# A change to a kernel

A Trainium2 kernel in raw Bass. Each change is traced through the code before it is run; then its result is given, and at the end why.

## The kernel

This version passes the check below. Parts that the changes do not touch are left out, as marked.

~~~python
import concourse.bass as bass
from concourse import mybir
from contextlib import ExitStack
P = 128
class Steps:
    def __init__(self, engine, sem):
        self.engine, self.sem, self.value, self.offset = engine, sem, 0, 0
    def mark(self, instruction):
        self.value += 1
        instruction.then_inc(self.sem, 1)
    def wait(self):
        self.engine.wait_ge(self.sem, self.value + self.offset)
    def done(self, instruction):
        self.mark(instruction)
        self.wait()
    def enter(self, index, per_turn):
        self.begun, self.per_turn, self.offset = self.value, per_turn, index * per_turn
    def leave(self, turns):
        assert self.value == self.begun + self.per_turn, self.value - self.begun
        self.value, self.offset = self.begun + turns * self.per_turn, 0
def gnn_moe_kernel(nc, x, src, dst, edge_weight, W, bias, W_gat, att_src, att_dst, b_gat,
                   ln_gamma, ln_beta, W1, b1, W2, b2, edge_index, out):
    F32, I32, F16, BF16 = mybir.dt.float32, mybir.dt.int32, mybir.dt.float16, mybir.dt.bfloat16
    ALU, ACT, AX = mybir.AluOpType, mybir.ActivationFunctionType, mybir.AxisListType.X
    ds = bass.ds
    N, D = x.shape
    KD = D // P
    NT = -(-N // P)
    N_LAST = N - (NT - 1) * P
    NP_ = NT * P
    E1 = src.shape[0]
    HALF = 13
    G = 2 * HALF
    NG = -(-E1 // (P * G))
    C1 = NG * G
    E1_LAST = E1 - (P - 1) * C1
    U = 8
    K1 = -(-((P * C1 + (P - 1) * NT) // P) // U) * U
    L = -(-(P * G + 2 * (P - 1) * NT) // P // 2) * 2
    EX, _, HID = W1.shape
# ... lines 41 to 43 left out
    ROW = CH + 2 * HEADS
    E2 = edge_index.shape[1]
    C2E = E2 // P
    C2 = NT + C2E
    U2 = 12
    T2 = -(-C2 // U2)
    C2T = T2 * U2
    CG = -(-C2T // NG)
    SUB = 4
    SUBS = U2 // SUB
    LOOPS = -(-NT // U2)
    COUNT_TURNS = 3
    RANK_0 = COUNT_TURNS
    PLACE_TURN = RANK_0 + T2
    MOVE_0 = PLACE_TURN + 1
    MARK_0 = MOVE_0 + T2
    SLOTS = 6
# ... lines 61 to 67 stand in the diff
    MIDDLE = float(NP_ // 2)
    NO_CHUNK = 4096.0
    BLK = 512
    TB = BLK // P
    NBLK = NT // TB
    assert NT == NBLK * TB + 1 and NP_ // 2 <= 2048
    ctx = ExitStack()
    with ctx:
        def sb(name, shape, dt=F32):
            return ctx.enter_context(nc.sbuf_tensor(name, shape, dt))
        def sem(name):
            return ctx.enter_context(nc.semaphore(name))
# ... lines 80 to 85 stand in the diff
        big_w = sb("big_w", [P, 2 * EX * KD * HID])
        big_h = sb("big_h", [P, 2 * KH * BLK])
        big_g = sb("big_g", [P, max(C2G * ROW, (C2T + 1) * NT)])
        big_y = sb("big_y", [P, 2 * TB * D])
        REGION = max(4 * K1 + 9 * C1, (4 * HEADS + 3) * C2)
        region = sb("region", [P, REGION])
        def part(place, start, shape, dt=F32):
            n = 1
            for s in shape:
                n *= s
            words = n if dt in (F32, I32) else -(-n // 2)
            assert start + words <= place.shape[1], (place.shape, start, shape)
            v = place[:, start:start + words]
            if dt is not F32:
                v = v.bitcast(dt)
            if len(shape) == 2:
                v = v.rearrange("p (a b) -> p a b", b=shape[1])
            elif len(shape) == 3:
                v = v.rearrange("p (a b c) -> p a b c", b=shape[1], c=shape[2])
            return v, start + words
        xT, _ = part(big_t, 0, [KD, NP_])
# ... lines 107 to 116 stand in the diff
        V20, _ = part(big_t, 0, [NS, C2])
        W1_sb, n_ = part(big_w, 0, [KD, EX, HID])
# ... lines 119 to 125 stand in the diff
        GT, _ = part(big_g, 0, [C2G, ROW])
        ochunk, n_ = part(big_g, 0, [2, HALF, L])
        pay_oh, n_ = part(big_g, n_, [2, HALF, 2 * L])
        PT, _ = part(big_g, 0, [C2T + 1, NT])
# ... lines 130 to 135 stand in the diff
        pack_i, n_ = part(region, n_, [K1], I32)
        n_sorting = n_
        lane1, n_ = part(region, n_, [C1])
        chunk1, n_ = part(region, n_, [C1])
        payload, n_ = part(region, n_, [2, C1])
        n_ranked = n_
        src1, n_ = part(region, n_, [C1], I32)
        dst1, n_ = part(region, n_, [C1], I32)
        tile1, n_ = part(region, n_, [C1])
# ... lines 145 to 151 stand in the diff
        lane2, n_ = part(region, n_, [C2T + LOOPS * U2])
        col2, n_ = part(region, n_, [C2T + LOOPS * U2])
        tmp2, n_ = part(region, n_, [C2T])
        tmp2i, n_ = part(region, n_, [C2T], I32)
        ad_e, n_ = part(region, 0, [HEADS, C2])
        e_e, n_ = part(region, n_, [HEADS, C2])
        f_e, n_ = part(region, n_, [HEADS, C2])
        s_e, n_ = part(region, n_, [HEADS, C2])
# ... lines 160 to 166 stand in the diff
        iota_k = sb("iota_k", [P, K1])
        iota_p = sb("iota_p", [P, 1])
        first_g, _ = part(big_h, 0, [NT, NG])
        bias_b = sb("bias_b", [P, D])
        w_sb = sb("w_sb", [P, KD, D])
# ... lines 172 to 175 left out
        b2_sb = sb("b2_sb", [EX, D])
# ... lines 177 to 179 left out
        eps_c = sb("eps_c", [P, 1])
        xn = sb("xn", [P, T5, D])
        xnT = sb("xnT", [P, T5, KD, P])
        bucket = sb("bucket", [P, 6, NT])
# ... lines 184 to 195 stand in the diff
        msgs, n_ = part(big_m, 0, [U, D])
        S1, _ = part(big_m, n_, [U, P])
        cnt = [part(big_m, i * NT * NG, [NT, NG])[0] for i in range(6)]
        cnt_i, _ = part(big_m, 6 * NT * NG, [NT, NG], I32)
        by_g = [part(big_y, i * NT * NG, [NG, NT])[0] for i in range(3)]
# ... lines 201 to 210 left out
        key_tile, _ = part(starts, 0, [C2], I32)
        node_sums, n_ = part(big_m, 0, [NT, NS])
        agg, n_ = part(big_m, n_, [NT, CH])
        agg2, n_gT = part(big_m, n_, [NT, CH])
        sc4 = sb("sc4", [P, EX, NT])
        gate = sb("gate", [P, EX, NT])
        rank4 = sb("rank4", [P, EX, NT])
        pair = sb("pair", [P, 6, NT])
# ... lines 219 to 235 stand in the diff
            cols_ready cols_T across_ready across_T exp_in exp_out
            sums_ready sums_sent var_c std_c wexp_in wexp_out
            gate_ready gate_T gate_T_copied gb_mm gb_used y_used out_ready out_sent""".split()
        S = {n: sem(n) for n in names}
        h_sent = [sem(f"h_sent{u}") for u in range(T5)]
# ... lines 241 to 246 stand in the diff
        @block.sync
        def _(sp):
            sp.wait_ge(S["pads_set"], 1)
            for place, array, landed in ((src1, src, "ld_src"), (dst1, dst, "ld_dst"),
                                         (payload[:, 0, :], edge_weight, "ld_wt")):
                sp.dma_start(place[0:P - 1, :], array[0:(P - 1) * C1].rearrange("(p c) -> p c", c=C1)).then_inc(S[landed], 16)
                sp.dma_start(place[P - 1:P, 0:E1_LAST], array[(P - 1) * C1:E1].rearrange("(p c) -> p c", p=1)).then_inc(S[landed], 16)
            sp.dma_start(xs[:, 0:NT - 1, :], x[0:(NT - 1) * P, :].rearrange("(t p) d -> p t d", p=P)).then_inc(S["ld_x"], 16)
            sp.dma_start(xs[0:N_LAST, NT - 1, :], x[(NT - 1) * P:N, :]).then_inc(S["ld_x"], 16)
            sp.dma_start(w_sb[:, :, :], W.rearrange("(k p) n -> p k n", p=P)).then_inc(S["ld_w"], 16)
            sp.dma_start(wgat_sb[:, :, :], W_gat.rearrange("(k p) n -> p k n", p=P)).then_inc(S["ld_w"], 16)
            sp.dma_start(bias_b[:, :], bias.unsqueeze(0).to_broadcast([P, D])).then_inc(S["ld_w"], 16)
            for i, v in enumerate((att_src, att_dst)):
                sp.dma_start(att_b[:, i, :], v.rearrange("h e -> (h e)").unsqueeze(0).to_broadcast([P, CH])).then_inc(S["ld_w"], 16)
            for i, v in enumerate((ln_gamma, ln_beta, b_gat)):
                sp.dma_start(gam_b[:, i, :], v.unsqueeze(0).to_broadcast([P, CH])).then_inc(S["ld_w"], 16)
            with nc.allow_non_contiguous_dma(reason="2048 bias words, once"):
                for e in range(EX):
                    sp.dma_start(b1_sb[:, e, :], b1[e, :].rearrange("(j p) -> p j", p=P)).then_inc(S["ld_w"], 16)
            sp.dma_start(b2_sb[:, :], b2).then_inc(S["ld_w"], 16)
            sp.dma_start(key2[:, NT:C2], edge_index[1, :].rearrange("(p c) -> p c", c=C2E)).then_inc(S["ld_keys"], 16)
            sp.dma_start(src2[:, NT:C2], edge_index[0, :].rearrange("(p c) -> p c", c=C2E)).then_inc(S["ld_keys"], 16)
            with sp.Fori(0, NT // T5) as i:
# ... lines 270 to 275 stand in the diff
                sp.dma_start(W2_sb[:, e, :, :], W2[e, :, :].rearrange("(k p) n -> p k n", p=P)).then_inc(S["ld_ffw"], 16)
            sp.wait_ge(S["table_ready"], 1)
            sp.dma_start(gat_dram.rearrange("(t p) r -> p t r", p=P), GT[:, 0:NT, :]).then_inc(S["table_sent"], 16)
            def store_y(tile0, tiles, e, nth):
                sp.wait_ge(S["y_ready"], nth)
                sp.dma_start(y_dram[ds(tile0 * P, tiles * P), e, :].rearrange("(t p) d -> p t d", p=P),
                             y_sb[:, e % 2, 0:tiles, :]).then_inc(y_stored[e % 2], 16)
            with sp.Fori(0, NBLK) as i:
# ... lines 284 to 287 left out
            sp.wait_ge(S["sums_ready"], 1)
            sp.dma_start(sums_dram.rearrange("(p c) s -> p (c s)", p=P), VS.rearrange("p c s -> p (c s)")).then_inc(S["sums_sent"], 16)
            for s in range(2):
                sp.wait_ge(y_stored[s], 16 * (EX // 2) * (NBLK + 1))
            sp.wait_ge(S["down_mm"], 2 * TB + EX * (NBLK * TB + 1))
            for t in range(NT):
                if t >= 3:
                    sp.wait_ge(S["y_used"], t - 2)
                sp.dma_start(y_in[:, t % 3, :, :], y_dram[t * P:(t + 1) * P, :, :]).then_inc(y_loaded[t % 3], 16)
                if t >= 3:
                    sp.wait_ge(S["out_ready"], t - 2)
                    sp.dma_start(out[(t - 3) * P:(t - 2) * P, :], xs[:, t - 3, :]).then_inc(S["out_sent"], 16)
            for t in range(NT - 3, NT):
                sp.wait_ge(S["out_ready"], t + 1)
                rows = P if t < NT - 1 else N_LAST
                sp.dma_start(out[t * P:t * P + rows, :], xs[0:rows, t, :]).then_inc(S["out_sent"], 16)
            sp.wait_ge(S["out_sent"], 16 * NT)
        @block.gpsimd
        def _(pool):
# ... lines 307 to 312 left out
            steps.mark(pool.memset(ident[:, :], 0.0))
            steps.mark(pool.memset(ones[:, :], 1.0))
            steps.mark(pool.memset(tri[:, :], 1.0))
# ... lines 316 to 318 left out
            for v, pattern, cm in ((iota16[:, :], [[1, 512]], 0), (iota_k[:, :], [[1, K1]], 0), (iota_p[:, :], [[0, 1]], 1)):
                steps.mark(pool.iota(v, pattern=pattern, base=0, channel_multiplier=cm, allow_small_or_imprecise_dtypes=True))
            steps.wait()
            steps.mark(pool.memset(first_g[:, :, 0:1], 0.0))
            steps.mark(pool.affine_select(out=ident[:, :], in_=ident[:, :], compare_op=ALU.not_equal, fill=1.0, base=0,
                                          pattern=[[-1, P]], channel_multiplier=1))
            steps.mark(pool.affine_select(out=tri[:, :], in_=tri[:, :], compare_op=ALU.is_gt, fill=0.0, base=0,
                                          pattern=[[1, P]], channel_multiplier=-1))
# ... lines 327 to 333 stand in the diff
            steps.mark(pool.memset(lo2, -1.0))
            steps.mark(pool.memset(hi2, -1.0))
# ... lines 336 to 344 stand in the diff
            for t in range(NT):
                steps.mark(pool.tensor_scalar(OH[:, :, t], hi2, float(t), None, ALU.is_equal))
            steps.wait()
            pool.nop().then_inc(S["tile_hots_ready"], 1)
            with pool.Fori(0, NG) as g:
                pool.wait_ge(S["hots_used"], g * 2 + 1)
                steps.enter(g, 1)
                steps.done(pool.tensor_copy(lane_now[:, :], lane1[:, ds(g * G, HALF)]))
                steps.leave(NG)
                pool.nop(nofuse=True)
                for c in range(HALF):
                    last = pool.tensor_scalar(olane1[:, 0, c, :], iota_k[:, 0:P], lane_now[:, c:c + 1], None, ALU.is_equal)
                last.then_inc(S["lane_hots_ready"], 1)
            pool.wait_ge(S["edges_ready"], 1)
            for u in range(T5):
                pool.wait_ge(h_sent[u], 16 * (NT // T5))
            def gather_turn(turn, side, slots, rows, numbers, table, free, copied, landed):
                pool.tensor_copy(idx_turn[:, side, 0:slots], numbers[:, ds(turn * slots, slots)]).then_inc(copied, 1)
                pool.wait_ge(copied, turn + 1)
                for u in range(slots):
                    pool.wait_ge(free, turn * slots + (u + 1))
                    pool.nop(nofuse=True)
                    pool.indirect_dma_start(rows[:, u, :], None, table,
                                            bass.IndirectOffsetOnAxis(ap=idx_turn[:, side, u:u + 1], axis=0)).then_inc(landed[u], 16)
# ... lines 369 to 375 left out
            pool.wait_ge(S["slots_free"], U + K1)
# ... lines 377 to 383 left out
        def ln_act(act, which):
            out_rows = (lambda i, u: h_out[:, u, :]) if which == "a" else (lambda i, u: GT[:, ds(i * T5 + u, 1), 0:CH])
            def copy(i, u):
# ... lines 387 to 389 left out
                nc.scalar.activation(xnT[:, u, :, :], view, ACT.Copy).then_inc(S[f"xnT_copied_{which}"], 1)
            def copy_whole(i, u):
                act.wait_ge(S[f"xnT_copied_{which}"], T5 + i * T5 + (u + 1))
                nc.scalar.activation(xT[:, :, ds((i * T5 + u) * P, P)], xnT[:, u, :, :], ACT.Copy).then_inc(S["xT_done"], 1)
            def take(i, u, first):
                act.wait_ge(S[f"proj_mm_{which}"], T5 + i * T5 + (u + 1))
                if which == "a" and not first:
                    act.wait_ge(h_sent[u], i * 16)
                width = D if which == "a" else CH
                nc.scalar.activation(out_rows(i, u), bank[5 + u % 3][:, 0:width], ACT.Copy).then_inc(S[f"proj_taken_{which}"], 1)
            def turn(i, first=False):
                for u in range(T5 + 1):
# ... lines 402 to 405 left out
                    if u:
                        take(i, u - 1, first)
            turn(0, True)
            with act.Fori(1, NT // T5) as i:
                turn(i)
        @block.scalar
        def _(act):
            act.nop().then_inc(S["xnT_copied_a"], T5)
            act.nop().then_inc(S["xnT_copied_b"], T5)
            act.nop().then_inc(S["proj_taken_a"], 2)
# ... lines 416 to 427 stand in the diff
                for u in range(CG):
                    last = nc.scalar.activation(ol1[:, u, :], iota16[:, 0:P], ACT.Square, scale=-1.0, bias=lo2[:, ds(g * CG + u, 1)])
                last.then_inc(S["squares_ready"], 1)
                act.wait_ge(S["squares_ready"], g + 1)
                nc.scalar.activation(ol1, ol1, ACT.Relu, scale=-2.0, bias=ones[:, 0:1]).then_inc(S["ol_ready"], 1)
                act.wait_ge(S["cnt_mm"], g + 2)
                nc.scalar.activation(CT[:, ds(g * CG, CG), :], bank[0][:, 0:CG * NT].rearrange("p (u t) -> p u t", u=CG),
                                     ACT.Copy).then_inc(S["cnt_copied"], 1)
                act.wait_ge(S["hots_used"], 2 + (g + 1) * 2)
                nc.scalar.activation(group_sb[:, :, :], bank[4][:, 0:2 * L].rearrange("p (v l) -> p v l", v=2),
                                     ACT.Copy).then_inc(S["group_copied"], 1)
                act.wait_ge(S["group_T_mm"], g + 1)
# ... lines 440 to 452 stand in the diff
                    for u in range(q * SUB, (q + 1) * SUB):
                        last = nc.scalar.activation(oval2[:, u, :], olane2[:, u, :], ACT.Copy, scale=val2[:, ds(i * U2 + u, 1)])
                    last.then_inc(S["perm_scaled"], 1)
            act.wait_ge(S["var_b"], 1)
            nc.scalar.activation(rstd[:, 1, :], rstd[:, 0, :], ACT.Sqrt).then_inc(S["std_b"], 1)
            ln_act(act, "b")
            def hidden(tokens, e, up_before, down_before):
                act.wait_ge(S["down_mm"], 2 * TB + down_before)
                for j in range(KH):
                    act.wait_ge(S["up_mm"], up_before + (j + 1))
                    nc.scalar.activation(h_ff[:, e % 2, j, 0:tokens], bank[j][:, 0:tokens], ACT.Gelu,
                                         bias=b1_sb[:, e, j:j + 1]).then_inc(S["up_free"], 1)
            def rows(tiles, e, down_before, stored_before):
                if stored_before is not None:
                    act.wait_ge(y_stored[e % 2], stored_before)
                for t in range(tiles):
                    act.wait_ge(S["down_mm"], 2 * TB + down_before + (t + 1))
                    nc.scalar.activation(y_sb[:, e % 2, t, :], bank[4 + t][:, 0:D], ACT.Copy).then_inc(S["down_taken"], 1)
                act.wait_ge(S["down_taken"], TB + down_before + tiles)
                act.nop().then_inc(S["y_ready"], 1)
            def block_act(i, first):
# ... lines 474 to 495 left out
        def ln_pe(pe, which):
            rhs = w_sb if which == "a" else wgat_sb
            width = D if which == "a" else CH
            def transpose(i, u):
                pe.wait_ge(S[f"xn_ready_{which}"], i * T5 + (u + 1))
                pe.wait_ge(S[f"xnT_copied_{which}"], i * T5 + (u + 1))
                for k in range(KD):
                    last = nc.tensor.transpose(bank[u][:, k * P:(k + 1) * P], xn[:, u, k * P:(k + 1) * P], ident[:, :])
                last.then_inc(S[f"xn_T_{which}"], 1)
# ... lines 505 to 511 left out
            with pe.Fori(0, NT // T5) as i:
# ... lines 513 to 519 left out
        def _(pe):
            pe.nop().then_inc(S["xn_T_a"], T5)
            pe.nop().then_inc(S["xn_T_b"], T5)
            pe.nop().then_inc(S["proj_mm_a"], T5)
            pe.nop().then_inc(S["proj_mm_b"], T5)
            pe.nop().then_inc(S["hots_used"], 2)
# ... lines 526 to 532 stand in the diff
            pe.wait_ge(S["counts_ready"], 1)
            flat = cnt[0][:, :, :].rearrange("p b g -> p (b g)")
            nc.tensor.matmul(bank[0][:, 0:NT * NG], tri[:, :], flat, start=True, stop=True)
            nc.tensor.matmul(bank[1][:, 0:NT * NG], ones[:, :], flat, start=True, stop=True).then_inc(S["counts_mm"], 1)
            pe.wait_ge(S["ends_ready"], 1)
            nc.tensor.matmul(bank[2][0:NT, 0:1], bucket[0:1, 3, :], ones[0:1, 0:1], start=True, stop=True).then_inc(S["ends_mm"], 1)
            pe.wait_ge(S["geq_ready"], 1)
# ... lines 540 to 548 stand in the diff
                for u in range(CG):
                    last = nc.tensor.matmul(bank[0][:, u * NT:(u + 1) * NT], ol1[:, u, :],
                                            OH[:, ds(g * CG + u, 1), :].rearrange("p a t -> p (a t)"), start=True, stop=True)
                last.then_inc(S["cnt_mm"], 1)
                pe.wait_ge(S["group_copied"], g + 1)
                pe.wait_ge(S["lane_hots_ready"], g + 1)
# ... lines 555 to 561 left out
                for v in range(2):
                    last = nc.tensor.transpose(bank[5][0:L, v * P:(v + 1) * P], group_sb[:, v, :], ident[:, :])
# ... lines 564 to 566 left out
                for v in range(2):
                    last = nc.tensor.matmul(bank[6 + v][:, 0:K1], group_T[:, v, :], ogc[:, :], start=False, stop=False)
                last.then_inc(S["moved_mm"], 1)
            for v in range(2):
                last = nc.tensor.matmul(bank[6 + v][:, 0:K1], zero_row[:, 0:P], zero_row[:, :], start=False, stop=True)
            last.then_inc(S["moved_all"], 1)
            def sum_chunk(turn, u):
                pe.wait_ge(S["onehot_ready"], turn * U + (u + 1))
                pe.wait_ge(S["agg_free"], turn * U + (u + 1))
                pe.wait_ge(gathered[u], turn * 16 + 16)
                nc.tensor.matmul(agg_bank(u), S1[:, u, :], msgs[:, u, :], start=True, stop=True).then_inc(S["slots_free"], 1)
            def move(k, q, into):
                pe.wait_ge(S["perm_scaled"], k * SUBS + (q + 1))
                for u in range(q * SUB, (q + 1) * SUB):
                    last = nc.tensor.matmul(into[:, 0:C2], oval2[:, u, :], ocol[:, u, :], start=False, stop=False)
                last.then_inc(S["perm_used"], 1)
            pe.wait_ge(S["cnt_copied"], NG + 1)
            for u in range(U):
                sum_chunk(0, u)
            pe.wait_ge(S["tot2_ready"], 1)
            nc.tensor.matmul(bank[2][:, 0:NT], tri[:, :], bucket[:, 0, :], start=True, stop=True)
            nc.tensor.matmul(bank[3][:, 0:NT], ones[:, :], bucket[:, 0, :], start=True, stop=True).then_inc(S["base2_mm"], 1)
# ... lines 589 to 620 stand in the diff
                sum_chunk(PLACE_TURN, u)
            def move_turn(k, into):
                for u in range(U):
                    sum_chunk(k + MOVE_0, u)
                    if u in (3, 5, 7):
                        move(k, (u - 3) // 2, into)
            with pe.Fori(0, T2) as i:
                move_turn(i, bank[2])
            with pe.Fori(T2, T2 + LOOPS) as i:
# ... lines 630 to 633 left out
            pe.wait_ge(S["agg_free"], K1 + AGG)
            pe.wait_ge(S["perm_taken"], 1)
            ln_pe(pe, "b")
            def up(tokens, e, off, up_before):
                for j in range(KH):
                    pe.wait_ge(S["up_free"], up_before + (j + 1))
                    for k in range(KD):
                        last = nc.tensor.matmul(bank[j][:, 0:tokens], W1_sb[:, k, e, j * P:(j + 1) * P],
                                                xT[:, k, ds(off, tokens)], start=(k == 0), stop=(k == KD - 1))
# ... lines 643 to 666 left out
            for q, (k, shift) in enumerate(((HEADS, 0), (HEADS, 0), (HEADS, 1), (NS, 0))):
                pe.wait_ge(S["cols_ready"], q + 1)
                nc.tensor.transpose(bank[0][0:k, 0:P], edge_cols[:, 0, 0:k], ident[:, :])
                nc.tensor.transpose(bank[0][0:k, P:2 * P], edge_cols[:, 1, 0:k], ident[:, :]).then_inc(S["cols_T"], 1)
                pe.wait_ge(S["across_ready"], q + 1)
                nc.tensor.transpose(bank[1][:, 0:k], across[0:k, 2, shift:shift + P], ident[0:k, 0:k]).then_inc(S["across_T"], 1)
            pe.wait_ge(S["gate_ready"], 1)
            for t in range(NT):
                nc.tensor.transpose(bank[2][0:EX, 0:P], gate[:, :, t], ident[:, :]).then_inc(S["gate_T"], 1)
                pe.wait_ge(S["gate_T_copied"], t + 1)
                if t >= 2:
                    pe.wait_ge(S["gb_used"], t - 1)
                nc.tensor.matmul(bank[3 + t % 2][:, 0:D], gT[:, t % 2, :], b2_sb[:, :], start=True, stop=True).then_inc(S["gb_mm"], 1)
        @block.vector
        def _(dve):
# ... lines 682 to 689 stand in the diff
            dve.wait_ge(S["ld_dst"], 32)
            dve.wait_ge(S["ld_wt"], 32)
            steps.mark(V.tensor_copy(payload[:, 1, :], dst1))
            steps.done(V.tensor_single_scalar(tmp1, src1, 7, ALU.logical_shift_right))
            steps.mark(V.tensor_copy(tile1, tmp1))
            steps.done(V.tensor_single_scalar(src1, src1, P - 1, ALU.bitwise_and))
            steps.done(V.tensor_copy(lane1, src1))
            steps.done(V.scalar_tensor_tensor(payload[:, 1, :], payload[:, 1, :], float(P), lane1, ALU.mult, ALU.add))
            with dve.Fori(0, NT // T5) as i:
                steps.enter(i, 2 * T5)
                for u in range(T5):
                    steps.mark(V.tensor_scalar(ind5[:, u, :], tile1, iota_k[:, ds(i * T5 + u, 1)], None, ALU.is_equal))
                steps.wait()
                for u in range(T5):
                    steps.mark(V.tensor_tensor_scan(cum1[:, ds(i * T5 + u, 1), :].rearrange("p a c -> p (a c)"),
                                                    ones[:, 0:1].to_broadcast([P, C1]), ind5[:, u, :], 0.0, ALU.mult, ALU.add))
                steps.wait()
                steps.leave(NT // T5)
            ends = cum1.rearrange("p b (g c) -> p b g c", c=G)[:, :, :, G - 1]
            steps.mark(V.tensor_copy(cnt[0][:, :, 0:1], ends[:, :, 0:1]))
            steps.done(V.tensor_tensor(cnt[0][:, :, 1:NG], ends[:, :, 1:NG], ends[:, :, 0:NG - 1], ALU.subtract))
# ... lines 711 to 757 left out
            V.tensor_scalar(geq[:, :], iota_k[0:NT, :], end_col[:, 0:1], None, ALU.is_ge).then_inc(S["geq_ready"], 1)
# ... lines 759 to 785 left out
            dve.nop().then_inc(S["ranks_done"], 1)
            def layer_norm(which):
# ... lines 788 to 799 left out
                with dve.Fori(0, NT // T5) as i:
                    for u in range(T5):
                        t = ds(i * T5 + u, 1)
                        dve.wait_ge(S[f"xn_T_{which}"], i * T5 + (u + 1))
                        V.tensor_scalar(xn[:, u, :], xs[:, t, :].rearrange("p a d -> p (a d)"),
                                        mv[:, t, 0:1].rearrange("p a s -> p (a s)"), rstd[:, 3, t],
                                        ALU.subtract, ALU.mult).then_inc(S[f"xn_ready_{which}"], 1)
# ... lines 807 to 820 left out
            with dve.Fori(0, NG) as g:
                steps.enter(g, 2)
                for half in range(2):
# ... lines 824 to 833 left out
                    for v in range(2):
                        last = V.tensor_tensor(view[:, :, v, :], ochunk[:, half, :, :], bc(payload[:, v, col], L), ALU.mult)
                    last.then_inc(S["hots_ready"], 1)
                dve.wait_ge(S["moved_mm"], g + 1)
                V.tensor_scalar(ogc[:, :], iota_k[0:L, :], global_chunk[0:L, 2, ds(g, 1)], None, ALU.is_equal).then_inc(S["ogc_ready"], 1)
                steps.leave(NG)
            dve.wait_ge(S["moved_all"], 1)
# ... lines 841 to 846 left out
            def dest_hots(turn, u):
                c = ds(turn * U + u, 1)
                V.tensor_scalar(S1[:, u, :], iota_k[:, 0:P], loc_s[:, c], w_s[:, c], ALU.is_equal, ALU.mult).then_inc(S["onehot_ready"], 1)
            def tiles_of(turn):
                return nc.values_load_multi_w_load_instructions(
                    tile_of_chunk[0:1, ds(turn * U, U)], engines=[mybir.EngineType.DVE], min_val=0, max_val=NT - 1)[1]
            def sum_chunk(turn, tiles, u, last=False):
                dve.wait_ge(S["slots_free"], U + turn * U + (u + 1))
                dve.wait_ge(S["agg_free"], AGG + turn * U + u)
                acc = xs[:, ds(tiles[u], 1), :].rearrange("p a d -> p (a d)")
                V.tensor_tensor(acc, acc, agg_bank(u), ALU.add).then_inc(S["agg_free"], 1)
                if not last:
                    dest_hots(turn + 1, u)
# ... lines 860 to 862 left out
            dve.wait_ge(S["cnt_copied"], NG + 1)
            tiles = tiles_of(0)
            for u in range(U):
                sum_chunk(0, tiles, u)
                if u < NT // T5:
                    some = slice(u * T5, (u + 1) * T5)
                    steps.mark(V.tensor_reduce(tot2[:, some], CT[:, :, some].rearrange("p c t -> p t c"), AX, ALU.add))
                if u == NT // T5 - 1:
                    steps.wait()
                    dve.nop().then_inc(S["tot2_ready"], 1)
            dve.wait_ge(S["base2_mm"], 1)
            steps.done(V.tensor_copy(bucket[:, 2, :], bank[3][:, 0:NT]))
            steps.done(V.tensor_tensor_scan(bucket[:, 3, :], ones[:, 0:NT], bucket[:, 2, :], 0.0, ALU.mult, ALU.add))
            steps.done(V.tensor_tensor(base2, bucket[:, 3, :], bucket[:, 2, :], ALU.subtract))
            steps.done(V.tensor_tensor(base2, base2, bank[2][:, 0:NT], ALU.add))
            steps.done(V.tensor_tensor(bucket[:, 4, :], base2, tot2, ALU.add))
            steps.done(V.tensor_scalar(endpos[:, :], bucket[:, 4, :], 1.0, None, ALU.subtract))
            steps.mark(V.tensor_copy(PT[:, 0, :], base2))
            for turn in range(1, COUNT_TURNS):
                tiles = tiles_of(turn)
                for u in range(U):
                    sum_chunk(turn, tiles, u)
                    for t in range((turn - 1) * U + u, NT, (COUNT_TURNS - 1) * U):
# ... lines 886 to 918 stand in the diff
            steps.done(V.tensor_copy(lane2[:, main], tmp2i))
            steps.done(V.scalar_tensor_tensor(col2[:, main], lane2[:, main], -float(C2), pos2, ALU.mult, ALU.add))
            for test, bound, sign in ((ALU.is_lt, 0.0, 1.0), (ALU.is_ge, float(C2), -1.0)):
                steps.done(V.tensor_scalar(tmp2, col2[:, main], bound, None, test))
                steps.mark(V.scalar_tensor_tensor(lane2[:, main], tmp2, -sign, lane2[:, main], ALU.mult, ALU.add))
                steps.done(V.scalar_tensor_tensor(col2[:, main], tmp2, sign * C2, col2[:, main], ALU.mult, ALU.add))
            again = slice(C2T, C2T + LOOPS * U2)
            steps.mark(V.tensor_copy(lane2[:, again], lane2[:, 0:LOOPS * U2]))
            steps.mark(V.tensor_copy(col2[:, again], col2[:, 0:LOOPS * U2]))
            steps.mark(V.memset(src_sorted[:, :], 0))
            tiles = tiles_of(PLACE_TURN)
            for u in range(U):
                sum_chunk(PLACE_TURN, tiles, u)
            steps.wait()
            def move_hots(k, q):
                dve.wait_ge(S["perm_used"], k * SUBS + (q + 1))
                for u in range(q * SUB, (q + 1) * SUB):
                    V.tensor_scalar(ocol[:, u, :], iota16[:, 0:C2], col2[:, ds(k * U2 + u, 1)], None, ALU.is_equal)
                V.tensor_tensor(olane2[:, q * SUB:(q + 1) * SUB, :], iota16[:, 0:P].unsqueeze(1).to_broadcast([P, SUB, P]),
                                lane2[:, ds(k * U2 + q * SUB, SUB)].unsqueeze(2).to_broadcast([P, SUB, P]),
                                ALU.is_equal).then_inc(S["perm_ready"], 1)
            def move_turn(k, last=False):
                tiles = tiles_of(k + MOVE_0)
# ... lines 942 to 948 left out
            dve.wait_ge(S["agg_free"], AGG + K1)
# ... lines 950 to 961 left out
            with dve.Fori(0, C2G // SLOTS) as i:
                for u in range(SLOTS):
                    dve.wait_ge(gat_in[u], i * 16 + 16)
                    V.tensor_copy(GT[:, ds(i * SLOTS + u, 1), :].rearrange("p a r -> p (a r)"), gat_slot[:, u, :]).then_inc(S["gat_free"], 1)
# ... lines 966 to 1113 left out
~~~

## The check

Each version is built for the chip and then run in the instruction-level simulator with its race detector on. The run must end, and the outputs must be finite and agree with the reference within bounds. A version can fail by a data race, a semaphore race, a deadlock, NaN or inf, wrong values, a read of memory that it has not written, or a refusal by the build. The simulator fills memory that was never written with NaN and refuses most reads of bytes that still belong to an earlier tile. The race detector takes semaphore waits and drains, with what follows from them, as order. Queue order serves between TensorE's matmuls and transposes, except in the row-tile case below; on another engine it does not order a compute instruction's write after an earlier compute instruction's read, whatever the distance. It also counts as data races, when nothing orders them, two engines on one PSUM bank and 32-partition quadrant, reads included; two matmuls from different row tiles of one tiling mode into one bank and quadrant; and two Pool instructions in which different Q7 cores both read or both write the same 16 partitions, the cores being counted from each operand's start partition. A wait on an engine's compute instruction covers its earlier compute instructions. Most reads of SBUF or PSUM bytes last written under another tensor's name are refused, padding included.

## Change 1, to the kernel above

~~~diff
--- before.py
+++ after.py
@@ -61,7 +61,7 @@
     C2G = -(-C2 // SLOTS) * SLOTS
     NS = CH + HEADS
     T5 = 5
-    assert CG * NG == C2T and K1 // U == MARK_0 + LOOPS and U2 % SUB == 0 and CG * NT <= 512
+    assert T2 % 2 == 0 and C2T % 3 == 0 and CG * NG == C2T and K1 // U == MARK_0 + LOOPS and U2 % SUB == 0 and CG * NT <= 512
     assert NT % T5 == 0 and P * C2E == E2 and HID % P == 0 and L <= P and 0 < E1_LAST <= C1
     LN_EPS = 1e-5
     BIG = 1e30
@@ -80,6 +80,7 @@
         h_dram = nc.dram_tensor("h_rows", [NP_, D], F32, kind="Internal").ap()
         gat_dram = nc.dram_tensor("gat_rows", [NP_, ROW], F32, kind="Internal").ap()
         sums_dram = nc.dram_tensor("gat_sums", [P * C2, NS], F32, kind="Internal").ap()
+        rows_dram = nc.dram_tensor("gat_key_rows", [C2T, 2, P], F16, kind="Internal").ap()
         y_dram = nc.dram_tensor("expert_rows", [NP_, EX, D], F32, kind="Internal").ap()
         xs = sb("xs", [P, NT, D])
         big_t = sb("big_t", [P, KD * NP_])
@@ -107,10 +108,11 @@
         ind5, n_ = part(big_t, 0, [T5, C1])
         at5, n_ = part(big_t, n_, [T5, C1])
         in5, n_ = part(big_t, n_, [T5, C1])
-        olT, n_ = part(big_t, 0, [U2, P])
-        ol2, n_ = part(big_t, n_, [U2, P], BF16)
-        s_mask, n_ = part(big_t, n_, [U2, P], BF16)
+        rows2, n_ = part(big_t, 0, [2, U2, 2 * P], F16)
+        rows2 = rows2.rearrange("p s u (v e) -> p s u v e", v=2)
+        olT0, n_ = part(big_t, n_, [U2, P])
         rsel, n_ = part(big_t, n_, [U2, NT])
+        same, n_ = part(big_t, n_, [U2, P], F16)
         ocol, n_ = part(big_t, 0, [U2, C2], F16)
         olane2, n_ = part(big_t, n_, [U2, P], F16)
         oval2, n_ = part(big_t, n_, [U2, P], F16)
@@ -119,7 +121,10 @@
         W2_sb, _ = part(big_w, n_, [EX, KH, D])
         cum1, _ = part(big_w, 0, [NT, C1], F16)
         OH, n_ = part(big_w, 0, [C2T, NT], BF16)
-        CT, _ = part(big_w, n_, [C2T, NT], BF16)
+        CT, n_ = part(big_w, n_, [C2T, NT], BF16)
+        TK = C2T // 3
+        key_rows, _ = part(big_w, n_, [3, 2 * P], F16)
+        key_rows = key_rows.rearrange("p b (v e) -> p b v e", v=2)[0:TK, :, :, :]
         VS, _ = part(big_w, 0, [C2, NS])
         h_ff, _ = part(big_h, 0, [2, KH, BLK])
         olane1, _ = part(big_h, 0, [2, HALF, P])
@@ -130,6 +135,7 @@
         y_sb, _ = part(big_y, 0, [2, TB * D])
         y_sb = y_sb.rearrange("p s (t d) -> p s t d", d=D)
         h_out, _ = part(big_y, 0, [T5, D])
+        olT = (olT0, part(big_y, 0, [U2, P])[0])
         idx_s, n_ = part(region, 0, [K1], I32)
         w_s, n_ = part(region, n_, [K1])
         loc_s, n_ = part(region, n_, [K1])
@@ -145,7 +151,7 @@
         place1, n_ = part(region, n_, [C1])
         tmp1, n_ = part(region, n_, [C1], I32)
         ol1, n_ = part(region, n_ranked, [CG, P], BF16)
-        lo2, n_ = part(region, n_, [C2T + U2])
+        lo2, n_ = part(region, n_, [C2T])
         hi2, n_ = part(region, n_, [C2T])
         val2, n_ = part(region, n_, [C2T + LOOPS * U2])
         pos2, n_ = part(region, n_sorting, [C2T])
@@ -160,7 +166,7 @@
         keep, n_ = part(region, n_, [C2])
         drop_f, n_ = part(region, n_, [C2])
         drop_r, n_ = part(region, n_, [C2])
-        ident, ident_b = sb("ident", [P, P]), sb("ident_b", [P, P], BF16)
+        ident = sb("ident", [P, P])
         tri = sb("tri", [P, P])
         ones = sb("ones", [P, P])
         iota16 = sb("iota16", [P, 512], F16)
@@ -184,12 +190,15 @@
         bucket_i = sb("bucket_i", [P, NT], I32)
         global_chunk = sb("global_chunk", [P, 3, NG])
         ogc = sb("ogc", [L, K1])
+        keyc2 = sb("keyc2", [P, C2T])
+        rank2 = sb("rank2", [P, C2T])
+        tri16 = sb("tri16", [P, P], F16)
         lane_now = sb("lane_now", [P, HALF])
         group_sb = sb("group_sb", [P, 2, L])
         group_T = sb("group_T", [L, 2, P])
         zero_row = sb("zero_row", [1, K1])
         end_col = sb("end_col", [NT, 1])
-        geq = sb("geq", [NT, K1])
+        geq = ogc[0:NT, :]
         tile_of_chunk = sb("tile_of_chunk", [1, K1], I32)
         idx_turn = sb("idx_turn", [P, 2, U], I32)
         big_m = sb("big_m", [P, U * (D + P)])
@@ -219,17 +228,17 @@
         gT = part(big_m, n_gT, [2, P])[0][0:EX, :, :]
         y_in = part(big_h, 0, [3, EX * D])[0].rearrange("p s (e d) -> p s e d", d=D)
         bank = [ctx.enter_context(nc.psum_tensor(f"bank{i}", [P, 512], F32)) for i in range(8)]
-        AGG = 2
+        AGG = 4
         def agg_bank(u):
-            return bank[u % AGG][:, 0:D]
+            return bank[(0, 1, 4, 5)[u % AGG]][:, 0:D]
         names = """ld_src ld_dst ld_wt ld_x ld_w ld_keys ld_ffw pads_set consts dve_step pool_step
             counts_ready counts_mm ends_ready ends_mm geq_ready geq_mm
             var_a std_a xn_ready_a xn_T_a xnT_copied_a proj_mm_a proj_taken_a
             var_b std_b xn_ready_b xn_T_b xnT_copied_b proj_mm_b proj_taken_b xT_done
             hots_ready hots_used group_copied group_T_mm group_T_copied ogc_ready moved_mm
             moved_all edges_ready onehot_ready slots_free idx_copied idx_read agg_free
-            ranks_done lane_hots_ready keys_ready tile_hots_ready squares_ready ol_ready cnt_mm cnt_copied tot2_ready base2_mm
-            ol2_ready ol2_T olT_copied s_mm s_masked r_mm r_used
+            ranks_done lane_hots_ready keys_ready tile_hots_ready squares_ready ol_ready cnt_mm cnt_copied tot2_ready base2_mm places_ready
+            keys_T keys_T_copied key_rows_sent olT_squares olT_ready ranked r_mm r_used
             perm_ready perm_scaled perm_used perm_mm perm_taken
             table_ready table_sent gat_free gat_idx_copied gat_idx_read
             up_mm up_free down_mm down_taken y_ready
@@ -241,6 +250,7 @@
         gathered = [sem(f"gathered{u}") for u in range(U)]
         gat_in = [sem(f"gat_in{u}") for u in range(SLOTS)]
         y_stored = [sem(f"y_stored{s}") for s in range(2)]
+        rows_landed = [sem(f"rows_landed{s}") for s in range(2)]
         y_loaded = [sem(f"y_loaded{s}") for s in range(3)]
         sums_in = sem("sums_in")
         block = ctx.enter_context(nc.Block())
@@ -270,6 +280,20 @@
                 for u in range(T5):
                     sp.wait_ge(S["proj_taken_a"], 2 + i * T5 + (u + 1))
                     sp.dma_start(h_dram[ds((i * T5 + u) * P, P), :], h_out[:, u, :]).then_inc(h_sent[u], 16)
+            sp.wait_ge(S["keys_T_copied"], 6)
+            sp.dma_start(rows_dram.rearrange("(b c) v e -> c b v e", b=3), key_rows[:, :, :, :]).then_inc(S["key_rows_sent"], 16)
+            sp.wait_ge(S["key_rows_sent"], 16)
+            sp.wait_ge(S["moved_all"], 1)
+            def load_rows(k, side):
+                sp.dma_start(rows2[:, side, :, :, :], rows_dram[ds(k * U2, U2), :, :].unsqueeze(0).to_broadcast([P, U2, 2, P])
+                             ).then_inc(rows_landed[side], 16)
+            for side in range(2):
+                load_rows(side, side)
+            with sp.Fori(1, T2 // 2) as i:
+                for side in range(2):
+                    sp.wait_ge(S["ranked"], i * 2 + side - 1)
+                    sp.wait_ge(S["olT_ready"], i * 2 + side - 1)
+                    load_rows(i * 2 + side, side)
             sp.wait_ge(S["perm_taken"], 1)
             for e in range(EX):
                 sp.dma_start(W1_sb[:, :, e, :], W1[e, :, :].rearrange("(k p) n -> p k n", p=P)).then_inc(S["ld_ffw"], 16)
@@ -327,7 +351,9 @@
             steps.mark(pool.iota(key2[:, 0:NT], pattern=[[P, NT]], base=0, channel_multiplier=1))
             steps.mark(pool.iota(src2[:, 0:NT], pattern=[[P, NT]], base=0, channel_multiplier=1))
             steps.wait()
-            steps.done(pool.tensor_copy(ident_b[:, :], ident[:, :]))
+            steps.done(pool.memset(tri16[:, :], 1.0))
+            steps.done(pool.affine_select(out=tri16[:, :], in_=tri16[:, :], compare_op=ALU.is_gt, fill=0.0, base=0,
+                                          pattern=[[-1, P]], channel_multiplier=1))
             pool.nop().then_inc(S["consts"], 1)
             pool.wait_ge(S["ranks_done"], 1)
             pool.wait_ge(S["ld_keys"], 32)
@@ -336,9 +362,12 @@
             steps.mark(pool.memset(val2, 0.0))
             steps.wait()
             steps.mark(pool.tensor_copy(lo2[:, 0:C2], key2[:, :]))
+            steps.mark(pool.memset(keyc2[:, :], 0.0))
             steps.mark(pool.tensor_copy(hi2[:, 0:C2], key_tile))
             steps.mark(pool.tensor_scalar(val2[:, 0:C2], src2[:, :], MIDDLE, None, ALU.subtract))
             steps.wait()
+            steps.done(pool.tensor_scalar(keyc2[:, 0:C2], hi2[:, 0:C2], float(P), MIDDLE, ALU.mult, ALU.subtract))
+            steps.mark(pool.tensor_tensor(keyc2[:, 0:C2], keyc2[:, 0:C2], lo2[:, 0:C2], ALU.add))
             steps.mark(pool.memset(val2[:, C2T:C2T + NT], 1.0))
             steps.wait()
             pool.nop().then_inc(S["keys_ready"], 1)
@@ -416,12 +445,14 @@
             act.nop().then_inc(S["proj_taken_b"], 2)
             act.nop().then_inc(S["group_copied"], 1)
             act.nop().then_inc(S["cnt_copied"], 1)
-            act.nop().then_inc(S["olT_copied"], 1)
             act.nop().then_inc(S["up_free"], KH)
             act.nop().then_inc(S["down_taken"], TB)
             act.wait_ge(S["var_a"], 1)
             nc.scalar.activation(rstd[:, 1, :], rstd[:, 0, :], ACT.Sqrt).then_inc(S["std_a"], 1)
             ln_act(act, "a")
+            for n in range(6):
+                act.wait_ge(S["keys_T"], n + 1)
+                nc.scalar.activation(key_rows[:, n // 2, n % 2, :], bank[n][0:TK, 0:P], ACT.Copy).then_inc(S["keys_T_copied"], 1)
             act.wait_ge(S["keys_ready"], 1)
             with act.Fori(0, NG) as g:
                 act.wait_ge(S["cnt_mm"], g + 1)
@@ -440,13 +471,21 @@
                 act.wait_ge(S["moved_mm"], g + 1)
                 nc.scalar.activation(group_T[:, :, :], bank[5][0:L, 0:2 * P].rearrange("p (v l) -> p v l", v=2),
                                      ACT.Copy).then_inc(S["group_T_copied"], 1)
-            with act.Fori(0, T2) as i:
-                act.wait_ge(S["ol2_T"], i + 1)
-                act.wait_ge(S["r_mm"], i + 1)
-                for b, n in enumerate((8, U2 - 8)):
-                    last = nc.scalar.activation(olT[:, 8 * b:8 * b + n, :],
-                                                bank[2 + b][:, :].bitcast(BF16)[:, 0:n * P].rearrange("p (u e) -> p u e", u=n), ACT.Copy)
-                last.then_inc(S["olT_copied"], 1)
+            def row_hots(i, side, first):
+                k = i * 2 + side
+                act.wait_ge(rows_landed[side], i * 16 + 16)
+                if not first:
+                    act.wait_ge(S["r_mm"], k - 1)
+                nc.scalar.activation(olT[side], rows2[:, side, :, 0, :], ACT.Square, scale=-1.0, bias=iota_p[:, 0:1]).then_inc(S["olT_squares"], 1)
+                act.wait_ge(S["olT_squares"], k + 1)
+                nc.scalar.activation(olT[side], olT[side], ACT.Relu, scale=-2.0, bias=ones[:, 0:1]).then_inc(S["olT_ready"], 1)
+            for u in range(T5):
+                act.wait_ge(h_sent[u], 16 * (NT // T5))
+            for side in range(2):
+                row_hots(0, side, True)
+            with act.Fori(1, T2 // 2) as i:
+                for side in range(2):
+                    row_hots(i, side, False)
             with act.Fori(0, T2 + LOOPS) as i:
                 for q in range(SUBS):
                     act.wait_ge(S["perm_ready"], i * SUBS + (q + 1))
@@ -526,7 +565,6 @@
             pe.nop().then_inc(S["moved_mm"], 1)
             pe.nop().then_inc(S["slots_free"], U)
             pe.nop().then_inc(S["cnt_mm"], 1)
-            pe.nop().then_inc(S["r_mm"], 1)
             pe.nop().then_inc(S["perm_used"], SUBS)
             pe.nop().then_inc(S["down_mm"], 2 * TB)
             pe.wait_ge(S["consts"], 1)
@@ -540,9 +578,13 @@
             nc.tensor.matmul(bank[3][0:1, 0:K1], ones[0:NT, 0:1], geq[:, :], start=True, stop=True).then_inc(S["geq_mm"], 1)
             pe.wait_ge(S["ld_w"], 16 * (8 + EX + 1))
             ln_pe(pe, "a")
+            pe.wait_ge(S["keys_ready"], 1)
+            for n in range(6):
+                nc.tensor.transpose(bank[n][0:TK, 0:P], (lo2, keyc2)[n % 2][:, n // 2 * TK:(n // 2 + 1) * TK], ident[:, :]).then_inc(S["keys_T"], 1)
             for v in range(2):
                 nc.tensor.matmul(bank[6 + v][:, 0:K1], zero_row[:, 0:P], zero_row[:, :], start=True, stop=False)
             pe.wait_ge(S["tile_hots_ready"], 1)
+            pe.wait_ge(S["keys_T_copied"], 6)
             with pe.Fori(0, NG) as g:
                 pe.wait_ge(S["ol_ready"], g + 1)
                 pe.wait_ge(S["cnt_copied"], g + 1)
@@ -589,32 +631,21 @@
             with pe.Fori(1, COUNT_TURNS) as i:
                 for u in range(U):
                     sum_chunk(i, u)
-            olT_b = olT.rearrange("p u e -> p (u e)").bitcast(BF16).rearrange("p (u e two) -> p u e two", u=U2, two=2)
-            with pe.Fori(0, T2) as i:
-                pe.wait_ge(S["ol2_ready"], i + 1)
-                pe.wait_ge(S["olT_copied"], i + 1)
-                for u in range(U2):
-                    last = nc.tensor.transpose(bank[2 + u // 8][:, :].bitcast(BF16)[:, (u % 8) * P:(u % 8 + 1) * P], ol2[:, u, :], ident_b[:, :])
-                last.then_inc(S["ol2_T"], 1)
-                for u in range(3):
-                    sum_chunk(i + RANK_0, u)
-                pe.wait_ge(S["olT_copied"], i + 2)
-                pe.wait_ge(S["s_masked"], i + 1)
-                for u in range(U2):
-                    rows = olT_b[:, u, :, 1]
-                    last = nc.tensor.matmul(bank[4 + u // 4][:, (u % 4) * P:(u % 4 + 1) * P], rows, rows, start=True, stop=True)
-                last.then_inc(S["s_mm"], 1)
-                for u in range(3, 6):
-                    sum_chunk(i + RANK_0, u)
-                pe.wait_ge(S["s_masked"], i + 2)
-                pe.wait_ge(S["r_used"], i + 1)
-                for u in range(U2):
-                    r = bank[7][:, u * NT:(u + 1) * NT]
-                    nc.tensor.matmul(r, olT[:, u, :], PT[:, ds(i * U2 + u, 1), :].rearrange("p a t -> p (a t)"), start=True, stop=False)
-                    last = nc.tensor.matmul(r, s_mask[:, u, :], OH[:, ds(i * U2 + u, 1), :].rearrange("p a t -> p (a t)"), start=False, stop=True)
-                last.then_inc(S["r_mm"], 1)
-                for u in range(6, U):
-                    sum_chunk(i + RANK_0, u)
+            pe.wait_ge(S["places_ready"], 1)
+            def rank_turn(i, side):
+                k = i * 2 + side
+                for u in range(U):
+                    sum_chunk(k + RANK_0, u)
+                    if u == 0:
+                        pe.wait_ge(S["olT_ready"], k + 1)
+                        pe.wait_ge(S["r_used"], k + 1)
+                        for c in range(U2):
+                            last = nc.tensor.matmul(bank[6 + side][:, c * NT:(c + 1) * NT], olT[side][:, c, :],
+                                                    PT[:, ds(k * U2 + c, 1), :].rearrange("p a t -> p (a t)"), start=True, stop=True)
+                        last.then_inc(S["r_mm"], 1)
+            with pe.Fori(0, T2 // 2) as i:
+                for side in range(2):
+                    rank_turn(i, side)
             for b in range(2):
                 nc.tensor.matmul(bank[2 + b][:, 0:C2], zero_row[:, 0:P], zero_row[:, 0:C2], start=True, stop=False)
             for u in range(U):
@@ -682,8 +713,7 @@
             steps = Steps(dve, S["dve_step"])
             V = nc.vector
             dve.nop().then_inc(S["agg_free"], AGG)
-            dve.nop().then_inc(S["r_used"], 1)
-            dve.nop().then_inc(S["s_masked"], 1)
+            dve.nop().then_inc(S["r_used"], 2)
             dve.nop().then_inc(S["gat_free"], SLOTS)
             dve.wait_ge(S["consts"], 1)
             dve.wait_ge(S["ld_src"], 32)
@@ -886,33 +916,30 @@
                         steps.mark(V.tensor_tensor_scan(PT[:, 1:C2T + 1, t], ones[:, 0:1].to_broadcast([P, C2T]), CT[:, :, t],
                                                         bucket[:, 1, t:t + 1], ALU.mult, ALU.add))
             steps.wait()
-            def row_one_hots(k):
-                V.tensor_tensor(ol2, iota16[:, 0:P].unsqueeze(1).to_broadcast([P, U2, P]),
-                                lo2[:, ds(k * U2, U2)].unsqueeze(2).to_broadcast([P, U2, P]), ALU.is_equal).then_inc(S["ol2_ready"], 1)
-            row_one_hots(0)
-            with dve.Fori(0, T2) as i:
-                steps.enter(i, 1)
-                tiles = tiles_of(i + RANK_0)
+            dve.nop().then_inc(S["places_ready"], 1)
+            def rank_turn(i, side):
+                k = i * 2 + side
+                tiles = tiles_of(k + RANK_0)
+                dve.wait_ge(rows_landed[side], i * 16 + 16)
                 for u in range(U):
-                    sum_chunk(i + RANK_0, tiles, u)
-                    if u in (3, 4, 5):
-                        if u == 3:
-                            dve.wait_ge(S["s_mm"], i + 1)
-                            dve.wait_ge(S["r_mm"], i + 1)
-                        b = u - 3
-                        last = V.tensor_tensor(s_mask[:, 4 * b:4 * b + 4, :], bank[4 + b][:, :].rearrange("p (u e) -> p u e", u=4),
-                                               tri[:, :].unsqueeze(1).to_broadcast([P, 4, P]), ALU.mult)
-                        if u == 5:
-                            last.then_inc(S["s_masked"], 1)
-                    if u == 6:
-                        dve.wait_ge(S["ol2_T"], i + 1)
-                        row_one_hots(i + 1)
-                dve.wait_ge(S["r_mm"], i + 2)
-                steps.done(V.tensor_tensor(rsel, bank[7][:, 0:U2 * NT].rearrange("p (u t) -> p u t", u=U2),
-                                           OH[:, ds(i * U2, U2), :], ALU.mult))
-                V.tensor_reduce(pos2[:, ds(i * U2, U2)], rsel, AX, ALU.add).then_inc(S["r_used"], 1)
-                steps.leave(T2)
-            dve.wait_ge(S["r_used"], T2 + 1)
+                    sum_chunk(k + RANK_0, tiles, u)
+                    for c in range(2 * u, min(2 * u + 2, U2)):
+                        last = V.scalar_tensor_tensor(same[:, c, :], rows2[:, side, c, 1, :], keyc2[:, ds(k * U2 + c, 1)], tri16[:, :],
+                                                      ALU.is_equal, ALU.mult, accum_out=rank2[:, ds(k * U2 + c, 1)])
+                        if c == U2 - 1:
+                            last.then_inc(S["ranked"], 1)
+                dve.wait_ge(S["r_mm"], k + 1)
+                steps.done(V.tensor_tensor(rsel, bank[6 + side][:, 0:U2 * NT].rearrange("p (u t) -> p u t", u=U2),
+                                           OH[:, ds(k * U2, U2), :], ALU.mult))
+                V.tensor_reduce(pos2[:, ds(k * U2, U2)], rsel, AX, ALU.add).then_inc(S["r_used"], 1)
+            with dve.Fori(0, T2 // 2) as i:
+                steps.enter(i, 2)
+                for side in range(2):
+                    rank_turn(i, side)
+                steps.leave(T2 // 2)
+            dve.wait_ge(S["r_used"], T2 + 2)
+            dve.wait_ge(S["ranked"], T2)
+            steps.done(V.tensor_tensor(pos2, pos2, rank2[:, :], ALU.add))
             main = slice(0, C2T)
             steps.done(V.tensor_scalar(tmp2, pos2, 1.0 / C2, 0.5 / C2 - 0.5, ALU.mult, ALU.add))
             steps.done(V.tensor_copy(tmp2i, tmp2))
~~~

### Trace

1. The diff, hunk by hunk.
- Assert adds `T2 % 2 == 0`, `C2T % 3 == 0`.
- New `rows_dram` [C2T, 2, P] F16.
- big_t: `rows2`, `olT0`, `same` replace `olT`, `ol2`, `s_mask`.
- big_w: `key_rows` after `CT`, TK partitions.
- `olT[1]` in big_y, over `h_out`.
- `lo2` loses U2 columns; `ident_b` goes.
- New `keyc2`, `rank2`, `tri16`; `geq` aliases `ogc[0:NT]`.
- AGG 2 to 4, banks 0, 1, 4, 5; semaphores renamed; `rows_landed`.
- SP: store of `key_rows`, loads of `rows2`.
- Pool: `tri16`, `keyc2`.
- ACT: six copies from banks 0 to 5; `row_hots`.
- PE: six transposes; `rank_turn` into banks 6, 7.
- DVE: `rank_turn` with `accum_out=rank2`; `pos2 += rank2`.

2. Sizes. N and E2 are not printed. NT = 4·NBLK + 1, NT % 5 == 0 and NP_//2 ≤ 2048 allow 5 or 25; U2·NT into one bank is 300 columns at 25. At NT = 25, MIDDLE = 1600 and `keyc2` lies in ±1600, exact in F16. C2 ≤ 512 (`iota16[:, 0:C2]`); TK ≤ 128 needs C2T ≤ 384, which cannot be formed here. The parity of T2 cannot be formed either. Semaphores: five removed, seven added, plus two.

3. Transposes into banks 0 to 5. PE waits only `keys_ready`. Are earlier readers of those banks done? `ln_act` reads `bank[u]` (0 to 4) and `bank[5 + u % 3]`, so bank 5 for u = 0 and 3. On PE, `ln_pe`'s last projection needs `xnT_copied` of u = 4 (wait in lines 505 to 511, left out). On ACT `turn` runs u = 0..5, with `take(i, u - 1)` after the copy of u if the left-out lines 402 to 405 hold the copy. So copy(4) precedes take(3): `xnT_copied` covers banks 0 to 4 but not take(3), which reads bank 5. Projection u = 4 goes to bank 6, u = 3 to bank 5. With the preset `proj_taken_a` of 2, a projection at step n waits for value about n + 1, meaning take n − 2 or earlier; take(3) is not covered by projection 4 through that wait. Another chain: `keys_ready` from Pool follows `ranks_done` from DVE. Does DVE wait for `proj_taken_a` before `ranks_done`? `layer_norm` is defined after `ranks_done` is raised, so layer norm "a" on DVE runs after it; that chain cannot cover take(3). So `nc.tensor.transpose(bank[5][0:TK, 0:P], ...)` (n = 5) has no printed order after ACT's read `bank[5 + u % 3][:, 0:width]` of the last turn.

4. Test against the old code. There the next PE writes after `ln_pe` were `bank[6 + v]` zero matmuls, with take(4) reading bank 7? 5 + 4 % 3 = 6, so take(4) reads bank 6, and take(2) bank 7. The old zero matmul writes bank 6 with no wait printed between it and `ln_pe(pe, "a")`. That passes, so `ln_pe` must end with a wait covering take(4) (lines 513 to 519, left out), since nothing printed sits between. A wait on take(4) covers ACT's earlier instructions, take(3) included. Step 3's suspicion is withdrawn: the order is forced by that bank 6 write. DVE's reads of banks 0 to 3 (counts, ends, geq) precede its `xn_ready_a` increments, in left-out lines; `ln_pe` already wrote banks 0 to 4 after them.

5. ACT copies into `key_rows`. big_w also held `cum1` [NT, C1] F16, read by DVE before `ranks_done`; chain `ranks_done` → `keys_ready` → `keys_T` → ACT closes it. Banks 0, 4, 5 are reused only after `pe.wait_ge(S["keys_T_copied"], 6)`. Output F16 in SBUF from PSUM F32 is legal. The store maps chunk b·TK + c to `key_rows[c, b]`, matching the transposed slice `n // 2 * TK`. All TK × 6 × P elements are written. Padding columns: `lo2` −1, `keyc2` 0.

6. Pool. `memset(keyc2)` then `steps.wait()`, `steps.done(tensor_scalar)`, then the add reads `lo2`, written before that wait. Operands all start at partition 0. `tri16[p, e]` = 1 where p − e > 0: earlier lanes counted, as `tri` used as lhsT did. Padding chunks get ranks 0..127 instead of 0, since all padded keys equal 0; `pos2` there becomes the lane, value `val2` = 0, so the move adds zero. For the `again` columns only chunks 0..LOOPS·U2 are copied, real ones. Closed.

7. `geq` over `ogc`. PE reads `geq` (`geq_mm`); DVE reads bank 3 afterwards in left-out lines, then writes `ogc`. NT ≤ L is needed for the slice; L ≈ (128·26 + 2·127·25)/128 → 76. Fits, same tensor name.

8. Deadlock over the new PE wait `keys_ready`: PE already waited `tile_hots_ready`, later on Pool. SP: `keys_T_copied` 6, `moved_all`, then loads; at i = 1, side 0, waits `ranked` ≥ 1, `olT_ready` ≥ 1: turn 0 readers of `rows2` side 0 done. Side 1 waits 2. Last trip k = T2 − 1 waits T2 − 2. `olT_ready` covers the Square that read `rows2`. `ranked` rides the last of twelve instructions. big_t earlier held `ind5`, `at5`, `in5`, before `moved_all`; `xs` staging elsewhere is in left-out lines.

9. `olT`. Side 1 overwrites `h_out`; ACT waits all `h_sent[u]` at full count. big_y's `by_g` belongs to the early phase. For k = 2, `r_mm` ≥ 1 (no preset now): turn 0's matmuls done. Square to Relu ordered by `olT_squares` k + 1. Relu(1 − 2d²) gives the one-hot, −1 padding gives 0.

10. Banks 6, 7. They held the `moved` sums, read by DVE after `moved_all`. PE's first `rank_turn` waits `places_ready`, raised after `steps.wait()` later on DVE; that wait on a later DVE instruction covers those reads (lines 841 to 846 left out; the old code wrote the same banks later). `r_used` preset 2: k = 2 waits 3, reduce of turn 0, after the done bank read. Each matmul has `start=True`, one per group; clearing bits leaves data. 

11. AGG = 4. PE chunk n waits `agg_free` ≥ n + 1, i.e. DVE add n − 4 done, same bank. Banks 4, 5 first used at turn 0, u = 2, 3. Their earlier readers: ACT's `group_sb` copy (bank 4) and `group_T` copy (bank 5) of g = NG − 1. PE's last moved matmul needs `group_T`, so waits `group_T_copied` (lines 564 to 566), covering both. Do later phases use banks 4, 5 while sums still run? `move_turn(i, bank[2])`, zero matmuls to banks 2, 3; the LOOPS turn is left out, with bank 3 zeroed for it. `K1 + AGG` waits follow the constant.

12. DVE neighbours. `same[:, c]` is rewritten every turn, write after write on DVE; between turns `steps.done` on a later instruction covers it. `rsel` write at k + 1 after the reduce of k reading it: no direct wait. Chain: DVE's own `agg_free` waits in turn k + 1, u ≥ 1, wait on add u − 1, later than the reduce; covered. `ocol` over `rows2`, `olT0`: after `r_used`, `ranked` T2, `r_mm`; covered. `olane2`/`oval2` likewise. `accum_out` with F16 output `same` may meet a low-precision accumulation check; `rank2` is F32, and the Trainium skill does not say. Whether the accumulator overwrites unwritten `rank2` is also not stated.

13. Semaphore form. `rows_landed[side]` gets its next DMA only after both waiters passed (`ranked`, `olT_ready`). `ranked` increments against SP waits are single-engine counts. `r_used` T2 + 2 matches.

14. Weighing. No fault follows from printed lines. Riskiest access: the transpose into bank 5 after ACT's take, closed only by the wait that `ln_pe` must end with. Next come the `accum_out` form, SBUF growth (`keyc2`, `rank2`, `tri16` against removed `geq`, `ident_b`) and the new asserts. The forecast is a pass.

Verdict before the run: it passes the check (chance of passing: 62 in 100).

### Result

The version passed the check.

## Why change 1 passed

A near version failed with a data race:

~~~text
RaceCondition: Single-core race (core 0)
WRITE(big_t) without proper synchronization with prior op WRITE(big_t) which is DVE instruction #509, but this WRITE is only synchronized with DVE instructions through #506.
[cut]
~~~

From that version to this one:

~~~diff
--- before.py
+++ after.py
@@ -113,5 +113,5 @@
         olT0, n_ = part(big_t, n_, [U2, P])
         rsel, n_ = part(big_t, n_, [U2, NT])
-        same, n_ = part(big_t, n_, [P], F16)
+        same, n_ = part(big_t, n_, [U2, P], F16)
         ocol, n_ = part(big_t, 0, [U2, C2], F16)
         olane2, n_ = part(big_t, n_, [U2, P], F16)
@@ -925,5 +925,5 @@
                     sum_chunk(k + RANK_0, tiles, u)
                     for c in range(2 * u, min(2 * u + 2, U2)):
-                        last = V.scalar_tensor_tensor(same, rows2[:, side, c, 1, :], keyc2[:, ds(k * U2 + c, 1)], tri16[:, :],
+                        last = V.scalar_tensor_tensor(same[:, c, :], rows2[:, side, c, 1, :], keyc2[:, ds(k * U2 + c, 1)], tri16[:, :],
                                                       ALU.is_equal, ALU.mult, accum_out=rank2[:, ds(k * U2 + c, 1)])
                         if c == U2 - 1:
~~~

The most fragile place is `same`, which twelve `V.scalar_tensor_tensor(...)` per turn write and no printed line reads; the wanted result leaves through `accum_out=rank2[...]`. For each u from 0 to 5, `for c in range(2 * u, min(2 * u + 2, U2))` issues two of them with no wait between. The deciding rule comes from the check's text and the message: two DVE writes to the same bytes need a wait or an explicit drain between them, and queue order does not count.

The near version has one `[P]` buffer, so c = 0 and c = 1 write the same big_t bytes. They are likely the reported pair. After `steps.wait()` covers the last scan, the add, `dest_hots` and c = 0 follow, which fits "through #506" against "#509".

Here `[U2, P]` and `same[:, c, :]` give each c its own bytes. A slot is rewritten only in turn k + 1, after `steps.done(V.tensor_tensor(rsel, ...))` of turn k. By the check's rule, that wait on a later DVE instruction covers all twelve writes.

The Trainium skill, page "VectorE: DVE Perf Modes", reports stale data for a same-engine read after a write; it does not say what two unordered writes do. Neither version was run on a chip (not run), and the simulator pass settles nothing there.

The trace in hindsight. The forecast was right. Step 12 decided it, closing `same` with `steps.done`, though step 14 ranked bank 5 riskier and did not name `same`.

Step 12's "`ocol` over `rows2`, `olT0`" is false: `ocol` takes 6·C2 ≤ 3072 words and `rows2` takes 2·12·256/2 = 3072, so `ocol` lies within `rows2`. Step 2 is wrong that C2T ≤ 384 cannot be formed: `bank[6 + v][:, 0:K1]` gives K1 ≤ 512, the assert gives K1 // U = 4 + 2·T2 + LOOPS ≤ 64, so T2 ≤ 29, C2T ≤ 348 and TK ≤ 116.

Step 4 inferred the closing wait of `ln_pe` from the old code passing, a guess at left-out lines. Steps 3, 7, 10 and 11 also rested on left-out lines.

The pass settles, for build and simulator, the new asserts, the TK partition limit, SBUF space, the `accum_out` form with F16 `same`, the unwritten `rank2`, and the order on bank 5.

To carry over. When a raw Bass change adds DVE instructions wanted only for `accum_out`, check their unread main output too.
